# A change to a kernel

A Trainium2 kernel in raw Bass. Each change is traced through the code before it is run; then its result is given, and at the end why.

## The inputs

The reference program's inputs, by name, type and shape:

~~~text
L0_attn_hidden_states: float32 [4, 1024, 128]
L0_attn_W_q: float32 [128, 128]
L0_attn_W_k: float32 [128, 128]
L0_attn_W_v: float32 [128, 128]
L0_attn_W_b: float32 [128, 4]
L0_attn_conv_w_q: float32 [128, 4]
L0_attn_conv_w_k: float32 [128, 4]
L0_attn_conv_w_v: float32 [128, 4]
L0_attn_fir_short_w: float32 [4, 32, 3]
L0_attn_fir_long_w: float32 [4, 32, 31]
L0_attn_W_fuse1: float32 [512, 256]
L0_attn_b_fuse1: float32 [256]
L0_attn_W_fuse2: float32 [256, 16]
L0_attn_b_fuse2: float32 [16]
L0_attn_others_log_tau: float32 [4]
L0_attn_norm_w: float32 [32]
L0_attn_W_o: float32 [128, 128]
L0_ffn_Wgate: float32 [128, 8]
L0_ffn_bgate: float32 [8]
L0_ffn_W1: float32 [8, 128, 256]
L0_ffn_b1: float32 [8, 256]
L0_ffn_W2: float32 [8, 128, 256]
L0_ffn_b2: float32 [8, 256]
L0_ffn_Wg: float32 [8, 256, 256]
L0_ffn_bg: float32 [8, 256]
L0_ffn_Wl: float32 [8, 256, 256]
L0_ffn_bl: float32 [8, 256]
L0_ffn_W3: float32 [8, 256, 128]
L0_ffn_b3: float32 [8, 128]
~~~

## The kernel

This version passes the check below. Parts that the changes do not touch are left out, as marked.

~~~python
import concourse.bass as bass
from concourse import mybir
from contextlib import ExitStack
FP = mybir.dt.float32
FR = mybir.dt.float32r
ALU = mybir.AluOpType
ACT = mybir.ActivationFunctionType
AX = mybir.AxisListType
SEQS, STEPS, D = 4, 1024, 128
HEADS, HD = 4, 32
CHUNK = 32
CPW = 4
WSTEPS = CHUNK * CPW
WINDOWS = STEPS // WSTEPS
WTOK = SEQS * WSTEPS
P = 128
EXPERTS, FF = 8, 256
FJ = FF // P
K_CONV, K_SHORT, K_LONG = 4, 3, 31
HALO = K_SHORT - 1
PARTS = 4
RUNS = CPW * SEQS
BLOCKS = SEQS * CPW * HEADS
KH = CHUNK // 2
TILE = 512
TILES = (2 * SEQS * STEPS + EXPERTS * (TILE - 1)) // TILE
SLOTS = TILES * TILE
CHUNKS = WINDOWS * CPW
LANES = TILES * CPW
MARK = 8
ROUND = 1.5 * 2 ** 23
MARKS = 2 * CHUNKS // MARK
UPS, GLW, DNS = 2 * FF, FJ * 2 * FF, FJ * D
SPLIT = UPS + GLW
HALF = SPLIT // 2
UPW, MIDW = 2 * UPS + 2 * FJ, 2 * GLW + DNS + 2 * FJ + D
EARLY = {"bgate": EXPERTS, "w_qkv": 4 * D}
LATE = {"conv_w": 3 * K_CONV, "short_w": K_SHORT, "tau": HEADS, "bf2": HEADS * 4, "bf1": 2, "nw": 1,
        "w_f2": 2 * HEADS * 4, "w_on": D, "w_fx": 2 * D, "w_f1": 3 * 2 * D}
LN_EPS, L2_EPS, RMS_EPS = 1e-5, 1e-6, 1e-5
FLOOR_MIN, FLOOR_MAX = 0.01, 0.1
class Seq:
    def __init__(self, sem):
        self.sem, self.n = sem, 0
    def mark(self, instruction):
        self.n += 1
        instruction.then_inc(self.sem, 1)
BANKS = 3
SP_, POOL_, ACT_, DVE_, PE_ = "sync gpsimd scalar vector tensor".split()
# ... lines 50 to 63 left out
FLOW = {
    "ln": [[(DVE_, 1.4)], [(POOL_, 1.7)]], "norm": [[(DVE_, 1.2)]],
    "rank": [[(DVE_, 0.7)]], "beta": [[(PE_, 1.3)], [(DVE_, 0.8)]], "beta_T": [[(ACT_, 0.25)]], "load_raw": [[(ACT_, 0.45, 7.0)]], "image": [[(ACT_, 1.2)], [(DVE_, 1.2)]], "image_out": [[(ACT_, 0.9, 7.0)]],
    "masks0": [[(POOL_, 7.2)]], "zeros": [[(POOL_, 1.4)]], "diag": [[(DVE_, 0.8)]], "xn_out": [[(SP_, 0.45, 3.0)]], "mark": [[(DVE_, 2.3)]], "owned": [[(PE_, 2.6)]], "own": [[(DVE_, 0.3)]],
    "choose": [[(DVE_, 5.0)], [(ACT_, 0.5)]], "count": [[(PE_, 1.2)]], "place": [[(DVE_, 9.0)]],
    "load_up": [[(POOL_, 1.1, 5.5)]], "load_mid": [[(POOL_, 1.1, 8.0)]],
    "load_xs": [[(POOL_, 5.1, 7.6)]],
    "up1": [[(PE_, 1.1)], [(ACT_, 0.7)]], "up2": [[(PE_, 1.1)]], "z": [[(DVE_, 0.75)], [(ACT_, 0.65)]], "zlow": [[(POOL_, 1.4)]],
    "mid_g": [[(PE_, 2.2)], [(ACT_, 0.7)]], "mid_l": [[(PE_, 2.2)]], "swish": [[(DVE_, 0.75)]], "times": [[(DVE_, 0.75)]],
    "down": [[(PE_, 2.0)]], "y_out": [[(DVE_, 0.75)], [(SP_, 0.5, 2.5)]],
    "fetch": [[(SP_, 0.5), (POOL_, 10.5, 13.0)]], "combine": [[(DVE_, 3.0)], [(SP_, 0.5, 2.5)]],
    "load_x": [[(SP_, 0.6, 5.0)]], "split_qkv": [[(ACT_, 0.9)], [(DVE_, 0.9)]],
    "project": [[(PE_, 1.2)], [(ACT_, 0.6)], [(POOL_, 0.9, 0.6)]], "conv0": [[(ACT_, 0.7)]], "conv": [[(DVE_, 0.8)]],
    "gate": [[(ACT_, 0.65)]], "silu": [[(DVE_, 0.7)]], "gate_T": [[(DVE_, 0.7)], [(ACT_, 0.6)]],
# ... lines 78 to 95 left out
PULL = {"blend": 350, "choose": 150, "combine": -600, "conv": -50, "conv0": -200, "count": -300, "delta_T_out": -50,
# ... lines 97 to 105 left out
SOLVE_LOADS = 2 * SEQS
TAKE, HANDOVER, SAME, NEAR, PASSES = "take a bank", 0.15, 0.07, 0.5, 3
def plan():
    tails = {}
    for _ in range(PASSES):
        order, stages = schedule(tails)
        after = {}
        for key, (length, before) in reversed(stages.items()):
            tails[key] = length + after.get(key, 0.0)
            for k in before:
                after[k] = max(after.get(k, 0.0), tails[key])
    return order
def schedule(tails):
# ... lines 119 to 121 left out
    def need(*stages):
        return "need", stages
    def leave(bank, name, count):
        banks[bank[0]] = (now["at"], (name, count))
        held.discard(bank[0])
    def first_load(w):
        yield "load_xt", w, 0, None
    def constants():
        yield need(("ln", 0, 0))
        yield "zeros", 0, 0, None
        yield need(("ln", WINDOWS // 2, 0))
        yield "masks0", 0, 0, None
        yield "diag", 0, 0, None
    def raws(par):
        yield need(("norm", 2, 0))
        for m in range(par, 2 * EXPERTS, 2):
            if m >= 2:
                yield need(("image", m - 2, 0))
            yield "load_raw", m, 0, None
    def norms():
        for w in range(WINDOWS):
            if w:
                yield need(("load_xt", w, 0))
            yield "ln", w, 0, None
            yield "norm", w, 0, None
    def xn_outs():
        for w in range(WINDOWS):
            yield need(("norm", w, 0))
            yield "xn_out", w, 0, None
    def marks():
        yield need(("place", 0, 0))
        yield need(("xn_out", WINDOWS - 1, 0))
        for m in range(MARKS):
            if m >= 2:
                yield need(("owned", m - 2, 0))
            yield "mark", m, 0, None
    def owners():
        for m in range(MARKS):
            yield need(("mark", m, 0))
            yield "owned", m, 0, None
        yield "own", 0, 0, None
    def turn(n):
        if n >= 2:
            yield need(("beta", n - 2, 0) if n < WINDOWS + 2 else ("up2", n - WINDOWS - 2, FJ - 1))
        bk = yield TAKE
        yield "turn", n, 0, bk
        yield "split", n, 0, bk
        leave(bk, "x_low", n + 1)
    def turns():
        for w in range(WINDOWS):
            yield need(("norm", w, 0))
            yield from turn(w)
    def route():
        for w in range(WINDOWS):
            yield need(("beta", w, 0))
            yield "rank", w, 0, None
        yield need(("masks0", 0, 0))
        yield "choose", 0, 0, None
        bk = yield TAKE
        yield "count", 0, 0, bk
        yield "place", 0, 0, bk
        leave(bk, "placed", 1)
    def rows():
        yield "split_qkv", 0, 0, None
        for w in range(WINDOWS):
            yield need(("split", w, 0))
            if w >= 2:
                yield need(("beta_T", w - 2, 0), ("rank", w - 2, 0))
            bk = yield TAKE
            yield "beta", w, 0, bk
            leave(bk, "rows", w + 1)
    def betas():
        for w in range(WINDOWS):
            yield need(("beta", w, 0))
            yield "beta_T", w, 0, None
    def images():
        for m in range(2 * EXPERTS):
            yield need(("load_raw", m, 0))
            if m >= 4:
                yield need(("image_out", m // 2 - 2, 0))
            yield "image", m, 0, None
    def image_outs(par):
        for e in range(par, EXPERTS, 2):
            yield need(("image", 2 * e + 1, 0))
            yield "image_out", e, 0, None
    def project(w, n):
        bk = yield TAKE
        yield "project", w, n, bk
        leave(bk, "pre", 3 * w + n + 1)
        yield "conv0", w, n, None
        for k in range(1, K_CONV):
            yield "conv", w, n * K_CONV + k, None
        yield "gate", w, n, None
        yield "silu", w, n, None
    def normed(w, n):
        yield "gate_T", w, n, None
        yield "sumsq", w, n, None
        yield "normed", w, n, None
# ... lines 220 to 251 left out
    def invert(w):
        if w >= 1:
            yield need(("inverse_out", w - 1, 0))
        yield need(("masks0", 0, 0), ("solve_in", w, 0))
        for i in range(1, KH):
            yield "solve_mul", w, i, None
            yield "solve_sum", w, i, None
        if w >= 2:
            yield need(("inv", w - 2, 0))
        yield "inverse_out", w, 0, None
    def filters(w):
        yield need(("v_act", w, 0))
        if w >= 1:
            yield need(("fir_s_T", w - 1, 0))
        for k in range(K_SHORT):
            yield "fir", w, k, None
    def long_filters(w):
        yield need(("v_T", w, 0))
        if w >= 1:
            yield need(("fir_l_T", w - 1, 0))
        bk = yield TAKE
        for k in range(PARTS):
            yield "fir_l", w, k, bk
        yield "fir_l_out", w, 0, bk
        leave(bk, "fir_l", w + 1)
# ... lines 277 to 354 left out
    def finish(w):
        yield need(("place", 0, 0), ("on_state", w, 0))
        yield "x_res", w, 0, None
        yield need(("rms", w, 0))
        bk = yield TAKE
        yield "o_T", w, 0, bk
        yield "o_T_out", w, 0, bk
        leave(bk, "o_T", w + 1)
        bk = yield TAKE
        yield "out", w, 0, bk
        yield "store", w, 0, bk
        leave(bk, "summed", w + 1)
    def expert_loads(kind, par, behind):
        yield need(("own", 0, 0) if kind == "load_xs" else ("image_out", EXPERTS - 1, 0), ("image_out", EXPERTS - 2, 0), ("place", 0, 0))
        for t in range(par, TILES, 2):
            if t >= 2:
                yield need(behind(t - 2))
            yield kind, t, 0, None
    def expert_turns():
        for t in range(TILES):
            yield need(("load_xs", t, 0))
            yield from turn(WINDOWS + t)
    def expert_ups():
        for g in range(TILES * FJ):
            t, j = divmod(g, FJ)
            yield need(("split", WINDOWS + t, 0), ("load_up", t, 0))
            if g >= 2:
                yield need(("zlow", (g - 2) // FJ, j))
            yield "up1", t, j, None
            if g:
                yield need(("z", (g - 1) // FJ, (g - 1) % FJ))
            yield "up2", t, j, None
    def expert_zs():
        for g in range(TILES * FJ):
            t, j = divmod(g, FJ)
            if t >= 2:
                yield need(("mid_l", t - 2, FJ - 1))
            yield need(("up2", t, j))
            yield "z", t, j, None
            yield "zlow", t, j, None
    def expert_mids():
        for g in range(TILES * FJ):
            t, j = divmod(g, FJ)
            yield need(("zlow", t, FJ - 1), ("load_mid", t, 0))
            if g:
                yield need(("swish", (g - 1) // FJ, (g - 1) % FJ))
            if t >= 2:
                yield need(("down", t - 2, 0))
            yield "mid_g", t, j, None
            if g:
                yield need(("times", (g - 1) // FJ, (g - 1) % FJ))
            yield "mid_l", t, j, None
    def expert_gates():
        for g in range(TILES * FJ):
            t, j = divmod(g, FJ)
            yield need(("mid_g", t, j))
            yield "swish", t, j, None
            yield need(("mid_l", t, j))
            yield "times", t, j, None
    def expert_downs():
        for t in range(TILES):
            yield need(("times", t, FJ - 1))
            bk = yield TAKE
            yield "down", t, 0, bk
            yield "y_out", t, 0, bk
            leave(bk, "y_sb", t + 1)
    def combine(w):
        yield need(("store", w, 0), ("y_out", TILES - 1, 0))
        if w >= 2:
            yield need(("combine", w - 2, 0))
        yield "fetch", w, 0, None
        yield "combine", w, 0, None
    def windows(stream):
        for w in range(WINDOWS):
            yield from stream(w)
    order = {e: [] for e in (SP_, POOL_, ACT_, DVE_, PE_)}
    clock = dict.fromkeys(order, 0.0)
    streams = [windows(recur), *(first_load(w) for w in range(1, WINDOWS)), constants(), raws(0), raws(1), image_outs(0), image_outs(1), norms(), xn_outs(), turns(), route(), marks(), owners(), rows(), betas(), windows(invert),
               windows(triangles), windows(attend), *(expert_loads("load_xs", n, lambda t: ("turn", WINDOWS + t, 0)) for n in range(2)),
               *(expert_loads("load_up", n, lambda t: ("z", t, FJ - 1)) for n in range(2)),
               *(expert_loads("load_mid", n, lambda t: ("y_out", t, 0)) for n in range(2)),
               expert_turns(), expert_ups(), expert_zs(), expert_mids(), expert_gates(), expert_downs(),
               windows(fuse), windows(mix), windows(finish), images(), windows(combine), windows(filters), windows(long_filters)]
    ready = [0.0] * len(streams)
    asked = [None] * len(streams)
    groups = [None] * len(streams)
    before = [[] for _ in streams]
# ... lines 442 to 506 left out
SIGNALS = (
# ... lines 508 to 520 left out
def layer(nc, hidden, early, late, expert_w, expert_plain, taps_in, out):
    ctx = ExitStack()
    with ctx:
        def sb(name, *shape, dt=FP):
            return ctx.enter_context(nc.sbuf_tensor(name, list(shape), dt))
        def bank(name):
            return ctx.enter_context(nc.psum_tensor(name, [P, 512], FP))
        S = {n: ctx.enter_context(nc.semaphore(n)) for n in SIGNALS}
        ORDER = plan()
        xn_d = nc.dram_tensor("xn_d", (WINDOWS, P, CPW * D), FP, kind="Internal").ap()
        y_d = nc.dram_tensor("y_d", (SLOTS, D), FP, kind="Internal").ap()
        xa_d = nc.dram_tensor("xa_d", (WINDOWS, P, 2, WTOK), FP, kind="Internal").ap()
        part_d = nc.dram_tensor("part_d", (WINDOWS, P, CPW * D), FP, kind="Internal").ap()
        up_d = nc.dram_tensor("up_d", (EXPERTS * P, UPW), FP, kind="Internal").ap()
        mid_d = nc.dram_tensor("mid_d", (EXPERTS * P, MIDW), FP, kind="Internal").ap()
        system_d = nc.dram_tensor("system_d", (2, HEADS, CHUNK, RUNS, CHUNK), FP, kind="Internal").ap()
        inverse_d = nc.dram_tensor("inverse_d", (2, 2, BLOCKS, KH, KH), FP, kind="Internal").ap()
# ... lines 538 to 542 left out
        def param(tile, sizes, name):
            at = sum(list(sizes.values())[:list(sizes).index(name)])
            return tile[:, at:at + sizes[name]]
# ... lines 546 to 555 left out
        before = sb("before", P, CHUNK)
# ... lines 557 to 568 left out
        picked = sb("picked", P, 2, CHUNKS)
        share = sb("share", P, 2, CHUNKS)
        slot_f = sb("slot_f", P, 2, CHUNKS)
        slot_i = sb("slot_i", P, 2, CHUNKS, dt=mybir.dt.int32)
        tiles_of, tiles_upto, base_of = (sb(n, P, EXPERTS) for n in ("tiles_of", "tiles_upto", "base_of"))
        row_f = sb("row_f", P, TILES)
        row_i = sb("row_i", P, TILES, dt=mybir.dt.int32)
        number = sb("number", P, P)
        tile_no = number[:, 0:TILES]
        token_f = sb("token_f", P, CHUNKS)
        lane_f, column_f = (sb(n, P, 2, CHUNKS) for n in ("lane_f", "column_f"))
        owner_i = sb("owner_i", P, LANES, dt=mybir.dt.int32)
        part_i = sb("part_i", P, 1, dt=mybir.dt.int32)
        part_no = sb("part_no", P, 1)
        backward = sb("backward", P, EXPERTS)
# ... lines 584 to 611 left out
        delta = sb("delta", P, CPW, D)
        delta_T = sb("delta_T", P, WTOK)
        quad_f, tile_f = (delta_T[:, n * 2 * CHUNKS:(n + 1) * 2 * CHUNKS].rearrange("p (k c) -> p k c", k=2) for n in range(2))
        count_i, token_i = delta_T[:, 2 * P:3 * P].bitcast(mybir.dt.int32), delta_T[:, 3 * P:3 * P + CHUNKS].bitcast(mybir.dt.int32)
        fir_s = sb("fir_s", P, CPW, SEQS, CHUNK)
        fir_l = sb("fir_l", P, CPW, SEQS, CHUNK)
        causal_bd, before_bd = (fir_s[:, c].rearrange("p b i -> p (b i)") for c in range(2))
# ... lines 619 to 639 left out
        y12 = [w_mid[0][:, n * 2 * TILE:(n + 1) * 2 * TILE].bitcast(FP).rearrange("p (k c d) -> p k c d", k=2, c=CPW)
               for n in range(2)]
# ... lines 642 to 646 left out
        column_is = [work[:, 3 * TILE + m * MARK * LANES:3 * TILE + (m + 1) * MARK * LANES].rearrange("p (n c) -> p n c", n=MARK)
                     for m in range(2)]
# ... lines 649 to 651 left out
        y_sb = [work[:, n * TILE:(n + 1) * TILE] for n in (6, 7)]
        ps_x1, ps_x2, ps_g, ps_l = (bank(n) for n in ("ps_x1", "ps_x2", "ps_g", "ps_l"))
        ps_state = bank("ps_state")
        shared = [bank(f"ps_shared{n}") for n in range(BANKS)]
        def runs(tile):
            return tile[:].rearrange("p c b i -> p (c b) i")
        def runs_flat(ap):
            return ap.rearrange("p (r i) -> p r i", i=CHUNK)
        def chunks(tile):
            flat = tile[:].rearrange("p c b i -> p c (b i)")
            return [flat[:, c, :] for c in range(CPW)]
        def over(ap, *shape):
            return ap.to_broadcast(list(shape))
        def heads_bc(ap):
            return over(ap.unsqueeze(3), P, CPW, HEADS, HD)
        def as_heads(ap):
            return ap.rearrange("p (c h e) -> p c h e", c=CPW, h=HEADS)
        def runs_bc(ap):
            return over(ap.unsqueeze(2), P, RUNS, HD)
        def head_rows(h):
            return slice(HD * h, HD * h + HD)
        def bias_of(n, t, j):
            c = n % 2 * FJ + j + (2 * UPS if n < 2 else 2 * GLW + DNS)
            return (w_up if n < 2 else w_mid)[t % 2][:, c:c + 1].bitcast(FP)
        def up_of(t, part, n, j):
            c = part * UPS + n * FF + j * P
            return w_up[t % 2][:, c:c + P]
        def b3_of(t):
            return w_mid[t % 2][:, MIDW - D:].bitcast(FP)
        def gl_of(t, part, k, n, j):
            c = part * GLW + (k * 2 + n) * FF + j * P
            return w_mid[t % 2][:, c:c + P]
        def down_of(t, k):
            c = 2 * GLW + k * D
            return w_mid[t % 2][:, c:c + D].bitcast(FP)
        def image_parts(m):
            e, mids = m // 2, HALF - UPS
            if m % 2:
                return [(w_mid[e % 2], slice(0, HALF), slice(mids, GLW), slice(GLW + mids, 2 * GLW))]
            return [(w_up[e % 2], slice(0, UPS), slice(0, UPS), slice(UPS, 2 * UPS)),
                    (w_mid[e % 2], slice(UPS, HALF), slice(0, mids), slice(GLW, GLW + mids))]
        def wins(tile, w):
            return tile[:, w * CPW:(w + 1) * CPW, :]
        def loads(n, ring):
            return n // ring + 1
        block = ctx.enter_context(nc.Block())
        @block.sync
        def _(sp):
            def flat(tile):
                return tile[:].rearrange("p c d -> p (c d)") if len(tile.shape) == 3 else tile
            sp.dma_start(flat(xt[0]), hidden[0]).then_inc(S["in_x0"], 16)
            for name, w, i, bk, freed in ORDER[SP_]:
# ... lines 704 to 706 left out
                elif name == "split" and w < WINDOWS:
                    sp.wait_ge(S["x_high"], w + 1)
                    sp.wait_ge(S["x_low"], w + 1)
                    sp.dma_start(xa_d[w], xr[par][:, :, :].bitcast(FP)).then_inc(S[f"in_xa_d{par}"], 16)
                elif name == "load_x":
                    sp.wait_ge(S[f"in_xa_d{par}"], 16 * loads(w, 2))
                    if w >= 3:
                        sp.wait_ge(S["fuse_ps"], 2 * (w - 2))
                        sp.wait_ge(S["qkv_ps"], 3 * (w - 2))
                    sp.dma_start(xa[w % 3][:, :, :].bitcast(FP), xa_d[w]).then_inc(S[f"in_xa{w % 3}"], 16)
                elif name == "xn_out":
                    sp.wait_ge(S["xn"], w + 1)
                    sp.dma_start(xn_d[w], flat(xt[w])).then_inc(S["in_xn"], 16)
                elif name == "y_out":
                    sp.wait_ge(S["y_sb"], w + 1)
                    sp.dma_start(y_d[w * TILE:(w + 1) * TILE, :].rearrange("(p c) d -> p (c d)", c=CPW), y_sb[par]).then_inc(
                        S[f"in_y_d{par}"], 16)
                elif name == "fetch":
                    sp.wait_ge(S["in_part"], 16 * (w + 1))
                    if w >= 2:
                        sp.wait_ge(S["in_out"], 16 * (w - 1))
                    sp.dma_start(flat(comb[par]), part_d[w]).then_inc(S[f"in_comb{par}"], 16)
                elif name == "combine":
                    sp.wait_ge(S["combined"], w + 1)
                    if w:
                        sp.wait_ge(S["in_out"], 16 * w)
# ... lines 733 to 739 left out
                elif name == "solve_in":
# ... lines 741 to 743 left out
                    for half in range(2):
                        for h in range(HEADS):
                            n0 = 64 * half + h * RUNS
                            own = slice(KH * half, KH * half + KH)
                            sp.dma_start(solve_L[n0:n0 + RUNS, :, :],
                                         system_d[par, h, own, :, own].rearrange("i n j -> n i j")).then_inc(S["in_solve"], 16)
                elif name == "inverse_out":
                    sp.wait_ge(S["solved"], w + 1)
# ... lines 752 to 780 left out
        def _(pool):
            seq = Seq(S["pool_seq"])
            def spread_halo(tile, halo):
                return pool.tensor_copy(tile[:, SEQS:, 0:halo], tile[:, 0:RUNS - SEQS, CHUNK:CHUNK + halo])
# ... lines 785 to 787 left out
            pool.affine_select(out=ident[:, :], in_=ident[:, :], compare_op=ALU.not_equal, fill=1.0, base=0,
                               pattern=[[-1, P]], channel_multiplier=1).then_inc(S["filled"], 1)
            for name, w, i, bk, freed in ORDER[POOL_]:
                par = w % 2
                beta = wins(beta_all, w) if w < WINDOWS else None
                if name == "masks0":
# ... lines 794 to 798 left out
                    pool.memset(steps_on[:, :, :], 1.0)
                    pool.memset(block_mask[:, :], 0.0)
                    pool.iota(count_i[:, :], [[1, P]], base=0, channel_multiplier=0)
                    pool.iota(token_i[:, :], [[WTOK, WINDOWS], [1, CPW]], base=0, channel_multiplier=CPW)
                    pool.iota(part_i[:, :], [[1, 1]], base=0, channel_multiplier=1)
                    pool.memset(parts[:, :, :], 0.0)
                    pool.memset(minus_first[:, :], 0.0)
# ... lines 806 to 813 left out
                    pool.affine_select(out=steps_on[:, :, :], in_=steps_on[:, :, :], compare_op=ALU.not_equal, fill=0.0,
                                       base=0, pattern=[[0, EXPERTS], [1, CHUNKS]], channel_multiplier=0)
                    pool.tensor_copy(number[:, :], count_i[:, :])
                    pool.tensor_copy(token_f[:, :], token_i[:, :])
                    seq.mark(pool.tensor_copy(part_no[:, :], part_i[:, :]))
                    pool.wait_ge(seq.sem, seq.n)
                    pool.tensor_scalar(backward[:, :], tile_no[:, 0:EXPERTS], -1.0, float(EXPERTS), ALU.mult, ALU.add)
# ... lines 821 to 872 left out
                elif name == "k_T":
# ... lines 874 to 878 left out
                    pool.tensor_tensor(k_b[par][:, :, :], k_n[par][:, :, :], runs_bc(beta_runs), ALU.mult)
                    pool.wait_ge(S["diag"], 1)
                    if w:
                        pool.wait_ge(S["system_raw"], CPW * w)
# ... lines 883 to 886 left out
                elif name == "load_xs":
                    pool.wait_ge(S["own"], 1)
                    if w >= 2:
                        pool.wait_ge(S["turned"], WINDOWS + w - 1)
                    for c in range(CPW):
                        pool.indirect_dma_start(xs[par][:, c, :], None, xn_d.rearrange("w p (c d) -> (w p c) d", c=CPW),
                                                bass.IndirectOffsetOnAxis(owner_i[:, w * CPW + c:w * CPW + c + 1], 0)).then_inc(
                                                    S[f"in_xs{par}"], 16)
                elif name == "load_up":
                    pool.wait_ge(S["placed"], 1)
                    if w < 2:
                        for n in range(2):
# ... lines 899 to 902 left out
                    pool.indirect_dma_start(w_up[par][:, :].bitcast(FP), None, up_d,
                                            bass.IndirectOffsetOnAxis(row_i[:, w:w + 1], 0)).then_inc(S[f"in_up{par}"], 16)
                elif name == "load_mid":
                    if w < 2:
                        pool.wait_ge(S["placed"], 1)
                        for n in range(2):
                            pool.wait_ge(S[f"in_image{n}"], 32 * EXPERTS // 2)
                        pool.wait_ge(S["in_plain"], 32)
                    else:
                        pool.wait_ge(S["o"], FJ * (w - 1))
                        pool.wait_ge(S["y_sb"], w - 1)
                    pool.indirect_dma_start(w_mid[par][:, :].bitcast(FP), None, mid_d,
                                            bass.IndirectOffsetOnAxis(row_i[:, w:w + 1], 0)).then_inc(S[f"in_mid{par}"], 16)
                elif name == "fetch":
                    if w < 2:
                        for n in range(2):
                            pool.wait_ge(S[f"in_y_d{n}"], 16 * ((TILES + 1 - n) // 2))
                    else:
                        pool.wait_ge(S["combined"], w - 1)
                    for c in range(CPW):
                        for k in range(2):
                            pool.indirect_dma_start(y12[par][:, k, c, :], None, y_d, bass.IndirectOffsetOnAxis(
                                slot_i[:, k, w * CPW + c:w * CPW + c + 1], 0)).then_inc(S[f"in_y12{par}"], 16)
                elif name == "fir_s_T":
                    pool.wait_ge(S["p_ctx"], w + 1)
                    pool.wait_ge(S["delta_again"], w + 1)
# ... lines 929 to 953 left out
                elif name == "zlow":
                    g, (high, low) = w * FJ + i, z[par][i]
                    pool.wait_ge(S["z_high"], g + 1)
                    pool.wait_ge(S["z"], g + 1)
                    pool.tensor_tensor(low[:, :], up1[i], high[:, :].bitcast(FP), ALU.subtract).then_inc(
                        S["z_low"], 1)
        @block.scalar
        def _(act):
# ... lines 962 to 966 left out
            for name, w, i, bk, freed in ORDER[ACT_]:
# ... lines 968 to 975 left out
                elif name == "image_out":
                    rows = slice(w * P, (w + 1) * P)
                    act.wait_ge(S["image_hi"], 2 * w + 2)
                    act.wait_ge(S["image_lo"], 2 * w + 2)
                    act.dma_start(up_d[rows, 0:2 * UPS], w_up[par][:, 0:2 * UPS].bitcast(FP)).then_inc(S[f"in_image{par}"], 16)
                    act.dma_start(mid_d[rows, 0:2 * GLW], w_mid[par][:, 0:2 * GLW].bitcast(FP)).then_inc(S[f"in_image{par}"], 16)
                elif name == "split":
                    act.wait_ge(S["turned"], w + 1)
# ... lines 984 to 1132 left out
        def _(dve):
            seq = Seq(S["dve_seq"])
            def follow(instruction):
                seq.mark(instruction)
                dve.wait_ge(seq.sem, seq.n)
            halfway = False
            for name, w, i, bk, freed in ORDER[DVE_]:
# ... lines 1140 to 1199 left out
                elif name == "place":
# ... lines 1201 to 1221 left out
                    for k, mine in enumerate((top1, top2)):
                        follow(dve.tensor_tensor(slot[:, :, :], mine[:, :, :], upto.rearrange("p e c -> p c e"), ALU.mult))
                        follow(dve.tensor_reduce(slot_f[:, k, :], slot[:, :, :], AX.X, ALU.add))
                    dve.tensor_copy(slot_i[:, :, :], slot_f[:, :, :]).then_inc(S["placed"], 1)
                    for whole, of, size in ((quad_f, slot_f, CPW), (tile_f, quad_f, P)):
                        follow(dve.tensor_scalar(whole, of[:, :, :], 1.0 / size, 0.5 / size - 0.5, ALU.mult, ALU.add))
                        follow(dve.tensor_scalar(whole, whole, ROUND, None, ALU.add))
                        follow(dve.tensor_scalar(whole, whole, -ROUND, None, ALU.add))
                    dve.scalar_tensor_tensor(lane_f[:, :, :], tile_f, -1.0 * P, quad_f, ALU.mult, ALU.add)
                    follow(dve.scalar_tensor_tensor(column_f[:, :, :], quad_f, -1.0 * CPW, slot_f[:, :, :], ALU.mult, ALU.add))
                    follow(dve.scalar_tensor_tensor(column_f[:, :, :], tile_f, 1.0 * CPW, column_f[:, :, :], ALU.mult, ALU.add))
                elif name == "mark":
                    k, at = w * MARK // CHUNKS, w * MARK % CHUNKS
                    dve.wait_ge(S["in_xn"], 16 * WINDOWS)
                    if w >= 2:
                        dve.wait_ge(S["owned"], w - 1)
                    for n in range(0, MARK, CPW):
                        dve.tensor_tensor(z[0][par][n // CPW][:, :].rearrange("p (n l) -> p n l", n=CPW),
                                          over(number[:, :].unsqueeze(1), P, CPW, P),
                                          over(lane_f[:, k, at + n:at + n + CPW].unsqueeze(2), P, CPW, P), ALU.is_equal)
                    for n in range(MARK):
                        made = dve.tensor_scalar(column_is[par][:, n, :], number[:, 0:LANES], column_f[:, k, at + n:at + n + 1],
                                                 token_f[:, at + n:at + n + 1], ALU.is_equal, ALU.mult)
                    made.then_inc(S["marks"], 1)
                elif name == "own":
                    dve.wait_ge(S["owned"], MARKS)
                    dve.tensor_copy(owner_i[:, :], ps_g[:, 0:LANES]).then_inc(S["own"], 1)
                elif name == "split_qkv":
                    dve.wait_ge(S["params_hi"], 1)
                    high, low = (part[:].rearrange("p n d -> p (n d)") for part in w_qkv)
                    dve.tensor_tensor(low, qkv_raw, high.bitcast(FP), ALU.subtract).then_inc(S["params_lo"], 1)
                    dve.wait_ge(S["params_hi"], 2)
                    dve.tensor_tensor(w_fx[1][:, :], fx_raw, w_fx[0][:, :].bitcast(FP), ALU.subtract).then_inc(S["params_lo"], 1)
                elif name == "conv":
                    n, k = i // K_CONV, i % K_CONV
# ... lines 1257 to 1460 left out
                elif name == "swish":
                    g, o = w * FJ + i, gated[par][i]
                    dve.wait_ge(S["sig_g"], g + 1)
                    dve.scalar_tensor_tensor(o, ps_g[:, :], bias_of(2, w, i), o, ALU.add, ALU.mult).then_inc(S["t"], 1)
                elif name == "times":
                    g, o = w * FJ + i, gated[par][i]
# ... lines 1467 to 1469 left out
                elif name == "y_out":
                    dve.wait_ge(S["y_ps"], w + 1)
                    if w >= 2:
                        dve.wait_ge(S[f"in_y_d{par}"], 16 * loads(w - 2, 2))
                    dve.tensor_tensor(y_sb[par].rearrange("p (c d) -> p c d", c=CPW), ps[:, :].rearrange("p (c d) -> p c d", c=CPW),
                                      over(b3_of(w).unsqueeze(1), P, CPW, D), ALU.add).then_inc(S["y_sb"], 1)
                elif name == "combine":
                    dve.wait_ge(S["chosen"], 1)
                    dve.wait_ge(S[f"in_comb{par}"], 16 * loads(w, 2))
                    dve.wait_ge(S[f"in_y12{par}"], 16 * 2 * CPW * loads(w, 2))
                    for k in range(2):
                        for c in range(CPW):
                            made = dve.scalar_tensor_tensor(comb[par][:, c, :], y12[par][:, k, c, :],
                                                            share[:, k, w * CPW + c:w * CPW + c + 1], comb[par][:, c, :],
                                                            ALU.mult, ALU.add)
                        if not k:
                            follow(made)
                    made.then_inc(S["combined"], 1)
        @block.tensor
        def _(pe):
            def product(to, weights, x, start=True, stop=True):
                for n, (a, b) in enumerate(((0, 0), (0, 1), (1, 0))):
                    made = pe.matmul(to, weights[a], x[b], start=start and n == 0, stop=stop and n == 2)
                return made
            def small(to, at, n, h, weights, x, start=True, stop=True):
                return pe.matmul(to[head_rows(h), at:at + n], weights, x, start=start, stop=stop, tile_position=(HD * h, HD * h),
                                 skip_group_check=True)
            def transposed(to, pieces, rows=P):
                for n, piece in enumerate(pieces):
                    made = pe.transpose(to[0:rows, n * P:(n + 1) * P], piece, ident[:, :])
                return made
            pe.wait_ge(S["in_early"], 16)
            pe.wait_ge(S["filled"], 1)
            for name, w, i, bk, freed in ORDER[PE_]:
# ... lines 1504 to 1508 left out
                if name == "turn":
# ... lines 1510 to 1512 left out
                    else:
                        pe.wait_ge(S[f"in_xs{par}"], 16 * CPW * loads(w - WINDOWS, 2))
                        tile = xs[par]
                    transposed(ps, [tile[:, c, :] for c in range(CPW)]).then_inc(S["turned"], 1)
# ... lines 1517 to 1528 left out
                elif name == "owned":
                    pe.wait_ge(S["marks"], w + 1)
                    for n in range(MARK):
                        made = pe.matmul(ps_g[:, 0:LANES], lane_is[par][n], column_is[par][:, n, :],
                                         start=w == 0 and n == 0, stop=w == MARKS - 1 and n == MARK - 1)
                    made.then_inc(S["owned"], 1)
                elif name == "project":
                    pe.wait_ge(S[f"in_xa{w % 3}"], 16 * loads(w, 3))
# ... lines 1537 to 1716 left out
    def attn(name):
        return np.asarray(inputs["L0_attn_" + name])
    def ffn(name):
        return np.asarray(inputs["L0_ffn_" + name])
    def rows(row):
        return np.broadcast_to(row, (P, row.size))
    def by_rows(t):
        return t.reshape(-1, P, t.shape[-1]).transpose(1, 0, 2).reshape(P, -1)
# ... lines 1725 to 1736 left out
    down = ffn("W3").reshape(EXPERTS, FJ, P, D).transpose(0, 2, 1, 3).reshape(EXPERTS, P, DNS)
# ... lines 1738 to 1750 left out
def kernel(**inputs):
    import numpy as np
    import concourse.bacc as bacc
    from concourse.bass_utils import run_bass_kernel_spmd
    nc = bacc.Bacc("TRN2", target_bir_lowering=False, num_devices=1)
    arrays = {n: np.ascontiguousarray(a) for n, a in packed(np, inputs).items()}
    aps = [nc.dram_tensor(n, a.shape, mybir.dt.from_np(a.dtype), kind="ExternalInput").ap() for n, a in arrays.items()]
    out = nc.dram_tensor("out", (WINDOWS, P, CPW * D), FP, kind="ExternalOutput").ap()
    layer(nc, *aps, out)
    said = run_bass_kernel_spmd(nc, [arrays], core_ids=[0]).results[0]["out"]
    return said.reshape(WINDOWS, SEQS, CHUNK, CPW, D).transpose(1, 0, 3, 2, 4).reshape(SEQS, STEPS, D)
~~~

## The check

Each version is built for the chip and then run in the instruction-level simulator with its race detector on. The run must end, and the outputs must be finite and agree with the reference within bounds. A version can fail by a data race, a semaphore race, a deadlock, NaN or inf, wrong values, a read of memory that it has not written, or a refusal by the build. The simulator fills memory that was never written with NaN and refuses most reads of bytes that still belong to an earlier tile. The race detector takes semaphore waits and drains, with what follows from them, as order. Queue order serves between TensorE's matmuls and transposes, except in the row-tile case below; on another engine it does not order a compute instruction's write after an earlier compute instruction's read, whatever the distance. It also counts as data races, when nothing orders them, two engines on one PSUM bank and 32-partition quadrant, reads included; two matmuls from different row tiles of one tiling mode into one bank and quadrant; and two Pool instructions in which different Q7 cores both read or both write the same 16 partitions, the cores being counted from each operand's start partition. A wait on an engine's compute instruction covers its earlier compute instructions. Most reads of SBUF or PSUM bytes last written under another tensor's name are refused, padding included.

## Change 1, to the kernel above

~~~diff
--- before.py
+++ after.py
@@ -64,14 +64,14 @@
 FLOW = {
     "ln": [[(DVE_, 1.4)], [(POOL_, 1.7)]], "norm": [[(DVE_, 1.2)]],
     "rank": [[(DVE_, 0.7)]], "beta": [[(PE_, 1.3)], [(DVE_, 0.8)]], "beta_T": [[(ACT_, 0.25)]], "load_raw": [[(ACT_, 0.45, 7.0)]], "image": [[(ACT_, 1.2)], [(DVE_, 1.2)]], "image_out": [[(ACT_, 0.9, 7.0)]],
-    "masks0": [[(POOL_, 7.2)]], "zeros": [[(POOL_, 1.4)]], "diag": [[(DVE_, 0.8)]], "xn_out": [[(SP_, 0.45, 3.0)]], "mark": [[(DVE_, 2.3)]], "owned": [[(PE_, 2.6)]], "own": [[(DVE_, 0.3)]],
+    "masks0": [[(POOL_, 7.2)]], "zeros": [[(POOL_, 1.4)]], "diag": [[(DVE_, 0.8)]], "xn_out": [[(SP_, 0.45, 3.0)]], "mark": [[(DVE_, 2.3)]], "owned": [[(PE_, 2.6)]], "own": [[(DVE_, 0.8)]],
     "choose": [[(DVE_, 5.0)], [(ACT_, 0.5)]], "count": [[(PE_, 1.2)]], "place": [[(DVE_, 9.0)]],
     "load_up": [[(POOL_, 1.1, 5.5)]], "load_mid": [[(POOL_, 1.1, 8.0)]],
     "load_xs": [[(POOL_, 5.1, 7.6)]],
     "up1": [[(PE_, 1.1)], [(ACT_, 0.7)]], "up2": [[(PE_, 1.1)]], "z": [[(DVE_, 0.75)], [(ACT_, 0.65)]], "zlow": [[(POOL_, 1.4)]],
     "mid_g": [[(PE_, 2.2)], [(ACT_, 0.7)]], "mid_l": [[(PE_, 2.2)]], "swish": [[(DVE_, 0.75)]], "times": [[(DVE_, 0.75)]],
-    "down": [[(PE_, 2.0)]], "y_out": [[(DVE_, 0.75)], [(SP_, 0.5, 2.5)]],
-    "fetch": [[(SP_, 0.5), (POOL_, 10.5, 13.0)]], "combine": [[(DVE_, 3.0)], [(SP_, 0.5, 2.5)]],
+    "down": [[(PE_, 2.0)]], "y_out": [[(DVE_, 0.75)]], "y_put": [[(POOL_, 5.1, 8.0)]],
+    "fetch": [[(SP_, 1.8, 4.5)]], "combine": [[(DVE_, 3.0)], [(SP_, 0.5, 2.5)]],
     "load_x": [[(SP_, 0.6, 5.0)]], "split_qkv": [[(ACT_, 0.9)], [(DVE_, 0.9)]],
     "project": [[(PE_, 1.2)], [(ACT_, 0.6)], [(POOL_, 0.9, 0.6)]], "conv0": [[(ACT_, 0.7)]], "conv": [[(DVE_, 0.8)]],
     "gate": [[(ACT_, 0.65)]], "silu": [[(DVE_, 0.7)]], "gate_T": [[(DVE_, 0.7)], [(ACT_, 0.6)]],
@@ -414,12 +414,18 @@
     def expert_downs():
         for t in range(TILES):
             yield need(("times", t, FJ - 1))
+            if t >= 2:
+                yield need(("y_put", t - 2, 0))
             bk = yield TAKE
             yield "down", t, 0, bk
             yield "y_out", t, 0, bk
             leave(bk, "y_sb", t + 1)
+    def expert_puts(par):
+        for t in range(par, TILES, 2):
+            yield need(("y_out", t, 0), ("own", 0, 0))
+            yield "y_put", t, 0, None
     def combine(w):
-        yield need(("store", w, 0), ("y_out", TILES - 1, 0))
+        yield need(("store", w, 0), ("y_put", TILES - 1, 0), ("y_put", TILES - 2, 0))
         if w >= 2:
             yield need(("combine", w - 2, 0))
         yield "fetch", w, 0, None
@@ -433,7 +439,7 @@
                windows(triangles), windows(attend), *(expert_loads("load_xs", n, lambda t: ("turn", WINDOWS + t, 0)) for n in range(2)),
                *(expert_loads("load_up", n, lambda t: ("z", t, FJ - 1)) for n in range(2)),
                *(expert_loads("load_mid", n, lambda t: ("y_out", t, 0)) for n in range(2)),
-               expert_turns(), expert_ups(), expert_zs(), expert_mids(), expert_gates(), expert_downs(),
+               expert_turns(), expert_ups(), expert_zs(), expert_mids(), expert_gates(), expert_downs(), expert_puts(0), expert_puts(1),
                windows(fuse), windows(mix), windows(finish), images(), windows(combine), windows(filters), windows(long_filters)]
     ready = [0.0] * len(streams)
     asked = [None] * len(streams)
@@ -528,7 +534,7 @@
         S = {n: ctx.enter_context(nc.semaphore(n)) for n in SIGNALS}
         ORDER = plan()
         xn_d = nc.dram_tensor("xn_d", (WINDOWS, P, CPW * D), FP, kind="Internal").ap()
-        y_d = nc.dram_tensor("y_d", (SLOTS, D), FP, kind="Internal").ap()
+        y_d = nc.dram_tensor("y_d", (1 + 2 * SEQS * STEPS + SLOTS, D), FP, kind="Internal").ap()
         xa_d = nc.dram_tensor("xa_d", (WINDOWS, P, 2, WTOK), FP, kind="Internal").ap()
         part_d = nc.dram_tensor("part_d", (WINDOWS, P, CPW * D), FP, kind="Internal").ap()
         up_d = nc.dram_tensor("up_d", (EXPERTS * P, UPW), FP, kind="Internal").ap()
@@ -569,15 +575,15 @@
         picked = sb("picked", P, 2, CHUNKS)
         share = sb("share", P, 2, CHUNKS)
         slot_f = sb("slot_f", P, 2, CHUNKS)
-        slot_i = sb("slot_i", P, 2, CHUNKS, dt=mybir.dt.int32)
         tiles_of, tiles_upto, base_of = (sb(n, P, EXPERTS) for n in ("tiles_of", "tiles_upto", "base_of"))
         row_f = sb("row_f", P, TILES)
         row_i = sb("row_i", P, TILES, dt=mybir.dt.int32)
         number = sb("number", P, P)
         tile_no = number[:, 0:TILES]
-        token_f = sb("token_f", P, CHUNKS)
+        token_f = sb("token_f", P, 2, CHUNKS)
         lane_f, column_f = (sb(n, P, 2, CHUNKS) for n in ("lane_f", "column_f"))
-        owner_i = sb("owner_i", P, LANES, dt=mybir.dt.int32)
+        spare_f = sb("spare_f", P, LANES)
+        owner_i, put_i = (sb(n, P, LANES, dt=mybir.dt.int32) for n in ("owner_i", "put_i"))
         part_i = sb("part_i", P, 1, dt=mybir.dt.int32)
         part_no = sb("part_no", P, 1)
         backward = sb("backward", P, EXPERTS)
@@ -612,7 +618,8 @@
         delta = sb("delta", P, CPW, D)
         delta_T = sb("delta_T", P, WTOK)
         quad_f, tile_f = (delta_T[:, n * 2 * CHUNKS:(n + 1) * 2 * CHUNKS].rearrange("p (k c) -> p k c", k=2) for n in range(2))
-        count_i, token_i = delta_T[:, 2 * P:3 * P].bitcast(mybir.dt.int32), delta_T[:, 3 * P:3 * P + CHUNKS].bitcast(mybir.dt.int32)
+        count_i, token_i = (delta_T[:, 2 * P + n:3 * P + n].bitcast(mybir.dt.int32) for n in (0, P))
+        spare_i = delta_T[:, 0:LANES].bitcast(mybir.dt.int32)
         fir_s = sb("fir_s", P, CPW, SEQS, CHUNK)
         fir_l = sb("fir_l", P, CPW, SEQS, CHUNK)
         causal_bd, before_bd = (fir_s[:, c].rearrange("p b i -> p (b i)") for c in range(2))
@@ -717,15 +724,19 @@
                 elif name == "xn_out":
                     sp.wait_ge(S["xn"], w + 1)
                     sp.dma_start(xn_d[w], flat(xt[w])).then_inc(S["in_xn"], 16)
-                elif name == "y_out":
-                    sp.wait_ge(S["y_sb"], w + 1)
-                    sp.dma_start(y_d[w * TILE:(w + 1) * TILE, :].rearrange("(p c) d -> p (c d)", c=CPW), y_sb[par]).then_inc(
-                        S[f"in_y_d{par}"], 16)
                 elif name == "fetch":
                     sp.wait_ge(S["in_part"], 16 * (w + 1))
-                    if w >= 2:
+                    if w < 2:
+                        for n in range(2):
+                            sp.wait_ge(S[f"in_y_d{n}"], 16 * CPW * ((TILES + 1 - n) // 2))
+                    else:
+                        sp.wait_ge(S["combined"], w - 1)
                         sp.wait_ge(S["in_out"], 16 * (w - 1))
                     sp.dma_start(flat(comb[par]), part_d[w]).then_inc(S[f"in_comb{par}"], 16)
+                    for k in range(2):
+                        first = 1 + k * SEQS * STEPS + w * WTOK
+                        sp.dma_start(y12[par][:, k].rearrange("p c d -> p (c d)"),
+                                     y_d[first:first + WTOK, :].rearrange("(p c) d -> p (c d)", c=CPW)).then_inc(S[f"in_y12{par}"], 16)
                 elif name == "combine":
                     sp.wait_ge(S["combined"], w + 1)
                     if w:
@@ -799,7 +810,10 @@
                     pool.memset(steps_on[:, :, :], 1.0)
                     pool.memset(block_mask[:, :], 0.0)
                     pool.iota(count_i[:, :], [[1, P]], base=0, channel_multiplier=0)
-                    pool.iota(token_i[:, :], [[WTOK, WINDOWS], [1, CPW]], base=0, channel_multiplier=CPW)
+                    for k in range(2):
+                        pool.iota(token_i[:, k * CHUNKS:(k + 1) * CHUNKS], [[WTOK, WINDOWS], [1, CPW]], base=1 + k * SEQS * STEPS,
+                                  channel_multiplier=CPW)
+                    pool.iota(spare_i[:, :], [[TILE, TILES], [1, CPW]], base=1 + 2 * SEQS * STEPS, channel_multiplier=CPW)
                     pool.iota(part_i[:, :], [[1, 1]], base=0, channel_multiplier=1)
                     pool.memset(parts[:, :, :], 0.0)
                     pool.memset(minus_first[:, :], 0.0)
@@ -814,7 +828,8 @@
                     pool.affine_select(out=steps_on[:, :, :], in_=steps_on[:, :, :], compare_op=ALU.not_equal, fill=0.0,
                                        base=0, pattern=[[0, EXPERTS], [1, CHUNKS]], channel_multiplier=0)
                     pool.tensor_copy(number[:, :], count_i[:, :])
-                    pool.tensor_copy(token_f[:, :], token_i[:, :])
+                    pool.tensor_copy(token_f[:].rearrange("p k c -> p (k c)"), token_i[:, 0:2 * CHUNKS])
+                    pool.tensor_copy(spare_f[:, :], spare_i[:, :])
                     seq.mark(pool.tensor_copy(part_no[:, :], part_i[:, :]))
                     pool.wait_ge(seq.sem, seq.n)
                     pool.tensor_scalar(backward[:, :], tile_no[:, 0:EXPERTS], -1.0, float(EXPERTS), ALU.mult, ALU.add)
@@ -913,16 +928,12 @@
                         pool.wait_ge(S["y_sb"], w - 1)
                     pool.indirect_dma_start(w_mid[par][:, :].bitcast(FP), None, mid_d,
                                             bass.IndirectOffsetOnAxis(row_i[:, w:w + 1], 0)).then_inc(S[f"in_mid{par}"], 16)
-                elif name == "fetch":
-                    if w < 2:
-                        for n in range(2):
-                            pool.wait_ge(S[f"in_y_d{n}"], 16 * ((TILES + 1 - n) // 2))
-                    else:
-                        pool.wait_ge(S["combined"], w - 1)
+                elif name == "y_put":
+                    pool.wait_ge(S["y_sb"], w + 1)
+                    pool.wait_ge(S["own"], 1)
                     for c in range(CPW):
-                        for k in range(2):
-                            pool.indirect_dma_start(y12[par][:, k, c, :], None, y_d, bass.IndirectOffsetOnAxis(
-                                slot_i[:, k, w * CPW + c:w * CPW + c + 1], 0)).then_inc(S[f"in_y12{par}"], 16)
+                        pool.indirect_dma_start(y_d, bass.IndirectOffsetOnAxis(put_i[:, w * CPW + c:w * CPW + c + 1], 0),
+                                                y_sb[par][:, c * D:(c + 1) * D], None).then_inc(S[f"in_y_d{par}"], 16)
                 elif name == "fir_s_T":
                     pool.wait_ge(S["p_ctx"], w + 1)
                     pool.wait_ge(S["delta_again"], w + 1)
@@ -1222,12 +1233,11 @@
                     for k, mine in enumerate((top1, top2)):
                         follow(dve.tensor_tensor(slot[:, :, :], mine[:, :, :], upto.rearrange("p e c -> p c e"), ALU.mult))
                         follow(dve.tensor_reduce(slot_f[:, k, :], slot[:, :, :], AX.X, ALU.add))
-                    dve.tensor_copy(slot_i[:, :, :], slot_f[:, :, :]).then_inc(S["placed"], 1)
                     for whole, of, size in ((quad_f, slot_f, CPW), (tile_f, quad_f, P)):
                         follow(dve.tensor_scalar(whole, of[:, :, :], 1.0 / size, 0.5 / size - 0.5, ALU.mult, ALU.add))
                         follow(dve.tensor_scalar(whole, whole, ROUND, None, ALU.add))
                         follow(dve.tensor_scalar(whole, whole, -ROUND, None, ALU.add))
-                    dve.scalar_tensor_tensor(lane_f[:, :, :], tile_f, -1.0 * P, quad_f, ALU.mult, ALU.add)
+                    dve.scalar_tensor_tensor(lane_f[:, :, :], tile_f, -1.0 * P, quad_f, ALU.mult, ALU.add).then_inc(S["placed"], 1)
                     follow(dve.scalar_tensor_tensor(column_f[:, :, :], quad_f, -1.0 * CPW, slot_f[:, :, :], ALU.mult, ALU.add))
                     follow(dve.scalar_tensor_tensor(column_f[:, :, :], tile_f, 1.0 * CPW, column_f[:, :, :], ALU.mult, ALU.add))
                 elif name == "mark":
@@ -1241,11 +1251,16 @@
                                           over(lane_f[:, k, at + n:at + n + CPW].unsqueeze(2), P, CPW, P), ALU.is_equal)
                     for n in range(MARK):
                         made = dve.tensor_scalar(column_is[par][:, n, :], number[:, 0:LANES], column_f[:, k, at + n:at + n + 1],
-                                                 token_f[:, at + n:at + n + 1], ALU.is_equal, ALU.mult)
+                                                 token_f[:, k, at + n:at + n + 1], ALU.is_equal, ALU.mult)
                     made.then_inc(S["marks"], 1)
                 elif name == "own":
                     dve.wait_ge(S["owned"], MARKS)
-                    dve.tensor_copy(owner_i[:, :], ps_g[:, 0:LANES]).then_inc(S["own"], 1)
+                    again, spare = (column_is[0][:, n, :] for n in range(2))
+                    follow(dve.tensor_scalar(again, ps_g[:, 0:LANES], 0.5 + SEQS * STEPS, -1.0 * SEQS * STEPS, ALU.is_gt, ALU.mult))
+                    dve.scalar_tensor_tensor(spare, ps_g[:, 0:LANES], 0.0, spare_f[:, :], ALU.is_equal, ALU.mult)
+                    follow(dve.scalar_tensor_tensor(again, ps_g[:, 0:LANES], -1.0, again, ALU.add, ALU.add))
+                    dve.tensor_scalar(owner_i[:, :], again, 0.0, None, ALU.max)
+                    dve.tensor_tensor(put_i[:, :], ps_g[:, 0:LANES], spare, ALU.add).then_inc(S["own"], 1)
                 elif name == "split_qkv":
                     dve.wait_ge(S["params_hi"], 1)
                     high, low = (part[:].rearrange("p n d -> p (n d)") for part in w_qkv)
@@ -1470,13 +1485,13 @@
                 elif name == "y_out":
                     dve.wait_ge(S["y_ps"], w + 1)
                     if w >= 2:
-                        dve.wait_ge(S[f"in_y_d{par}"], 16 * loads(w - 2, 2))
+                        dve.wait_ge(S[f"in_y_d{par}"], 16 * CPW * loads(w - 2, 2))
                     dve.tensor_tensor(y_sb[par].rearrange("p (c d) -> p c d", c=CPW), ps[:, :].rearrange("p (c d) -> p c d", c=CPW),
                                       over(b3_of(w).unsqueeze(1), P, CPW, D), ALU.add).then_inc(S["y_sb"], 1)
                 elif name == "combine":
                     dve.wait_ge(S["chosen"], 1)
                     dve.wait_ge(S[f"in_comb{par}"], 16 * loads(w, 2))
-                    dve.wait_ge(S[f"in_y12{par}"], 16 * 2 * CPW * loads(w, 2))
+                    dve.wait_ge(S[f"in_y12{par}"], 16 * 2 * loads(w, 2))
                     for k in range(2):
                         for c in range(CPW):
                             made = dve.scalar_tensor_tensor(comb[par][:, c, :], y12[par][:, k, c, :],
~~~

### Trace

1. The hunks in order.
 - FLOW: `own` costs more, `y_out` keeps only its DVE part, `y_put` is a new Pool stage, and `fetch` is SP only.
 - Plan: `expert_downs` needs `y_put` of t-2, `expert_puts` is new, and `combine` needs the last two puts.
 - `y_d` grows to 1+8192+SLOTS rows.
 - `slot_i` goes; `token_f` gets two planes; `spare_f` and `put_i` are new.
 - Views `token_i` (128 wide) and `spare_i` lie in `delta_T`.
 - SP: the `y_out` store goes, and `fetch` loads `y12` with plain DMAs.
 - Pool: three iotas and two copies change, and scatter `y_put` replaces gather `fetch`.
 - DVE: `placed` moves to the `lane_f` instruction, `mark` takes `token_f[:, k]`, and `own` becomes five instructions.
 - Waits on `in_y_d` and `in_y12` are rescaled.

2. Constants. TILES = 12280//512 = 23, SLOTS = 11776, CHUNKS = 32, LANES = 92, MARKS = 8. `y_d` has 19969 rows. The top `spare_i` value is 8193+22·512+4·127+3 = 19968, the last row. It is in bounds.

3. Does `spare_i` clobber a live view? It takes `delta_T` columns 0..91, `count_i` takes 256..383, and `token_i` takes 384..511. The iotas fill 64 columns of `token_i`, and the copy reads `token_i[:, 0:2 * CHUNKS]`, the same 64. `quad_f` (0..63) and `tile_f` (64..127) overlap `spare_i`, but DVE writes them in `place`, which the plan puts after `masks0`. The copy into `spare_f` stands before `seq.mark(...part_no...)` and its Pool wait, so a later masks signal covers it. The line that raises that signal is left out; the spare copy sits beside the `number` copy, which DVE also needs. The iota-to-copy order likewise rests on left-out lines between them, and the new iotas stand before the existing `part_i` iota. All start at partition 0, so each Q7 core keeps its own 16 partitions.

4. Plan. Could `y_put` lack a key in PULL? PULL opens alphabetically with "blend", while "beta" is a FLOW stage and is absent, so missing keys are tolerated. `expert_puts(0)` ends at t=22 and `expert_puts(1)` at 21, exactly the two that `combine` needs. `down` t follows `y_put` t-2, which agrees with the `in_y_d` wait of DVE `y_out`. `y_put` needs `y_out` and `own`, as its waits do. `load_mid` still waits for `y_sb`, a signal from DVE that does not depend on its own tile's put. No cycle shows.

5. Index values. `token_f` for plane k, window w, column c and partition p is 1+4096k+512w+4p+c, from 1 to 8192. `mark` 0..3 use k=0 and 4..7 use k=1; `at` is 0, 8, 16, 24. Each slot gets at most one choice, so `ps_g` holds that value or 0.

6. Is 8191 exact through the matmul? It needs 13 significant bits where 4095 needed 12, so a reduced float32r product would matter. `column_is` is sliced from `work` without a bitcast, as is `y_sb`, which is stored directly to the FP `y_d`; by contrast FR tiles here carry `.bitcast(FP)`. So the moving operand is FP. The line for `lane_is` is left out; an FP partner is the consistent reading, and its values are 0 or 1. This closes only as far as that unseen dtype.

7. `own` arithmetic.
 - v=0: the first `again` is 0, then -1, and the max gives owner 0; spare is spare_f, so put is the spare row.
 - v=1: owner 0, put 1.
 - v=4096: owner 4095.
 - v=4097: exceeds 4096.5, again -4096, then 4096-4096 = 0, owner 0, put 4097.
 - v=8192: owner 4095.
 All are exact fp32 integers converted to int32. Each instruction has at most one PSUM input, which the Trainium skill's PSUM page requires.

8. `own` ordering. The first `again` is followed by a wait. `spare` is issued next, then the second `again` with `follow`; that wait covers both. `owner_i` and `put_i` then read finished data, and the increment sits on the last instruction, so `load_xs` sees `owner_i`. `ps_g` is last read by the signalling instruction. The expert users of `ps_g` descend from `load_xs`, which waits `own` ≥ 1.

9. Does the scratch in `column_is[0]` race? DVE first waits `owned` ≥ 8, so PE has read every mark. It occupies `work` columns 1536..1719, already overwritten by marks. The two buffers end at 3008, below `y_sb` at 3072. Possible later users such as `gated` come after `load_xs`, hence after `own`. A left-out user waiting only on `owned` cannot be excluded, though none is printed.

10. `placed` moved later. `row_i` is written in the left-out beginning of `place`, so the wait still covers it. `column_f` reads `quad_f` and `tile_f` after `placed`, but these reads stood after it before as well, and moving a signal later gives away no cover. `lane_f` has no `follow`, yet the next `follow` is on a later DVE instruction and covers it before `mark` reads it. No printed reader of `slot_i` remains.

11. Scatter destinations. `lane_f` = quad-128·tile and `column_f` = slot-4·quad+4·tile, so slot 512t+4p+c is at `put_i[p, 4t+c]`. The source is `y_sb[par][:, c*D:(c+1)*D]` on partition p, the same slot. The Trainium skill's DMA page demands unique indices within one scatter and warns about overlapping writes; each token-choice number occurs once and each spare row belongs to one slot, so even the four DMAs in flight name disjoint rows. How precisely the detector resolves indirect rows is not printed; by the actual bytes they do not meet.

12. `y_sb` reuse. `y_put` 0 raises `in_y_d0` by 64, and `y_out` 2 waits 16·4·1 = 64. `y_out` 22 waits 64·11 = 704, after puts 0,2,..,20. Put t+2 is issued only after `y_sb` t+3, itself behind that wait, so increments of two puts do not mix.

13. `fetch`. SP waits 64·12 = 768 on `in_y_d0` and 64·11 = 704 on `in_y_d1`, which is every put. All rows 1..8192 are then written, since every token has two choices. For w=0, k=0 the rows are 1..512 and for w=7, k=1 they are 7681..8192. `(p c)` gives row first+4p+c, matching `token_f`. Row 0 is never read.

14. `y12` lies in `w_mid[0]`: 2048 columns of 2436. Its last reader, `y_out` 22 with `b3_of(22)`, precedes `y_sb` 23, `y_put` 22 and the 768. PE and ACT reads precede that through `y_ps` and `sig_g`. For w=2 SP waits `combined` ≥ 1, so combine 0 has read `y12[0]`, and `in_out` ≥ 16 frees `comb[0]`. Two DMAs give 32 per window, and DVE waits 32·loads: 32 for w=0, 128 for w=6. The two loads sit in the same planned SP stage, and the old Pool waits moved with them.

15. Weighing. No certain fault shows. The riskiest new access is the scatter into `y_d` read back by plain DMAs, closed by `sp.wait_ge(S[f"in_y_d{n}"], 16 * CPW * ...)` and by the disjoint indices. Remaining doubt lies in the unseen `lane_is` dtype and the treatment of concurrent scatters. The forecast is a pass.

Verdict before the run: it passes the check (chance of passing: 80 in 100).

### Result

The version passed the check.

## Why change 1 passed

A near version failed with a data race:

~~~text
RaceCondition: Single-core race (core 0)
WRITE(y_d) without proper synchronization with prior op WRITE(y_d) that updates in_y_d0 to 80, but this WRITE only waited on in_y_d0 >= 64. Both are SDMA packets (numbered per (queue, engine) ring, over the whole run, in the order their producers registered them): prior is packets on SWDGE queue 0 (qPoolDynamic) engines 8,9,10,11,12,13,14,15 (#52 on engine 0); current is packets on SWDGE queue 0 (qPoolDynamic) engines 8,9,10,11,12,13,14,15 (#53 on engine 0): the two DMAs spray these bytes over their engines differently (or the simulator does not know which engine moves which byte of one of the [cut]
[cut]
~~~

From that version to this one:

~~~diff
--- before.py
+++ after.py
@@ -535,5 +535,5 @@
         ORDER = plan()
         xn_d = nc.dram_tensor("xn_d", (WINDOWS, P, CPW * D), FP, kind="Internal").ap()
-        y_d = nc.dram_tensor("y_d", (1 + 2 * SEQS * STEPS, D), FP, kind="Internal").ap()
+        y_d = nc.dram_tensor("y_d", (1 + 2 * SEQS * STEPS + SLOTS, D), FP, kind="Internal").ap()
         xa_d = nc.dram_tensor("xa_d", (WINDOWS, P, 2, WTOK), FP, kind="Internal").ap()
         part_d = nc.dram_tensor("part_d", (WINDOWS, P, CPW * D), FP, kind="Internal").ap()
@@ -583,4 +583,5 @@
         token_f = sb("token_f", P, 2, CHUNKS)
         lane_f, column_f = (sb(n, P, 2, CHUNKS) for n in ("lane_f", "column_f"))
+        spare_f = sb("spare_f", P, LANES)
         owner_i, put_i = (sb(n, P, LANES, dt=mybir.dt.int32) for n in ("owner_i", "put_i"))
         part_i = sb("part_i", P, 1, dt=mybir.dt.int32)
@@ -619,4 +620,5 @@
         quad_f, tile_f = (delta_T[:, n * 2 * CHUNKS:(n + 1) * 2 * CHUNKS].rearrange("p (k c) -> p k c", k=2) for n in range(2))
         count_i, token_i = (delta_T[:, 2 * P + n:3 * P + n].bitcast(mybir.dt.int32) for n in (0, P))
+        spare_i = delta_T[:, 0:LANES].bitcast(mybir.dt.int32)
         fir_s = sb("fir_s", P, CPW, SEQS, CHUNK)
         fir_l = sb("fir_l", P, CPW, SEQS, CHUNK)
@@ -812,4 +814,5 @@
                         pool.iota(token_i[:, k * CHUNKS:(k + 1) * CHUNKS], [[WTOK, WINDOWS], [1, CPW]], base=1 + k * SEQS * STEPS,
                                   channel_multiplier=CPW)
+                    pool.iota(spare_i[:, :], [[TILE, TILES], [1, CPW]], base=1 + 2 * SEQS * STEPS, channel_multiplier=CPW)
                     pool.iota(part_i[:, :], [[1, 1]], base=0, channel_multiplier=1)
                     pool.memset(parts[:, :, :], 0.0)
@@ -827,4 +830,5 @@
                     pool.tensor_copy(number[:, :], count_i[:, :])
                     pool.tensor_copy(token_f[:].rearrange("p k c -> p (k c)"), token_i[:, 0:2 * CHUNKS])
+                    pool.tensor_copy(spare_f[:, :], spare_i[:, :])
                     seq.mark(pool.tensor_copy(part_no[:, :], part_i[:, :]))
                     pool.wait_ge(seq.sem, seq.n)
@@ -1252,9 +1256,10 @@
                 elif name == "own":
                     dve.wait_ge(S["owned"], MARKS)
-                    again = column_is[0][:, 0, :]
+                    again, spare = (column_is[0][:, n, :] for n in range(2))
                     follow(dve.tensor_scalar(again, ps_g[:, 0:LANES], 0.5 + SEQS * STEPS, -1.0 * SEQS * STEPS, ALU.is_gt, ALU.mult))
+                    dve.scalar_tensor_tensor(spare, ps_g[:, 0:LANES], 0.0, spare_f[:, :], ALU.is_equal, ALU.mult)
                     follow(dve.scalar_tensor_tensor(again, ps_g[:, 0:LANES], -1.0, again, ALU.add, ALU.add))
                     dve.tensor_scalar(owner_i[:, :], again, 0.0, None, ALU.max)
-                    dve.tensor_copy(put_i[:, :], ps_g[:, 0:LANES]).then_inc(S["own"], 1)
+                    dve.tensor_tensor(put_i[:, :], ps_g[:, 0:LANES], spare, ALU.add).then_inc(S["own"], 1)
                 elif name == "split_qkv":
                     dve.wait_ge(S["params_hi"], 1)
~~~

The riskiest part is the four scatters of each `y_put`: they share one wait on `y_sb` and one on `own`, and nothing orders them against each other. They are safe only if no two name the same row of `y_d`. A slot holding a choice gets its own number from 1 to 8192. An empty slot sums to 0 in `ps_g`; `spare` then adds `spare_f`, and `dve.tensor_tensor(put_i[:, :], ps_g[:, 0:LANES], spare, ALU.add)` gives it row 8193+512t+4p+c, at most 19968, the last row.

The near version copied `ps_g` straight into `put_i`, so every empty slot wrote row 0. Its message has a write of `y_d` raising `in_y_d0` to 80 against another that waited only for 64. 64 is the completed `y_put` 0 and 80 adds one DMA, so the pair is likely the first scatter of `y_put` 2 and a later one of the same stage.

The rule comes from the message: two of GpSimd's DMAs writing the same bytes need a semaphore wait or an explicit drain between them. The DMA page agrees that nothing orders DMAs across engines and asks for unique indices inside one scatter. Row 0 is never fetched, so the near version's output on a chip would likely survive (not run).

The trace in hindsight. The forecast was right. Step 11 decided it, with step 7's v=0 case: unique choice numbers and one spare row per slot make concurrent scatters disjoint. One reason in step 14 misses: "Its last reader, `y_out` 22 with `b3_of(22)`" is true of `w_mid[0]`, but not of the bytes of `y12`. Those are columns 0 to 2047, while `b3_of` starts at 2308; the last readers there are the gate and linear matmuls, which finish earlier. The conclusion stands. Steps 3, 6, 9, 10 and part of 14 rested on left-out lines: the masks signal, the dtype of `lane_is`, other users of `work`, where `row_i` is written, and the PE and ACT waits. The pass settles these for the simulator, and shows that the detector accepts scatters whose actual rows differ.

To carry over. When a gather is turned into a scatter whose DMAs are in flight together, check the destination of padding or empty slots as well as of real ones: a shared dump row is a write-write race even if nobody reads it, and a spare row per slot removes it.
